# Shorter warm-up of the chunked scan (WARM 56 to 52), with the staging of the first-norm input rows rearranged to match

A Trainium2 kernel in Tile, reviewed for correctness before it was run.

## The reference

~~~python
import numpy as np
import jax
import jax.numpy as jnp
def _softmax(x, axis=-1):
    return jax.nn.softmax(x, axis=axis)
def _gelu(x):
    return jax.nn.gelu(x, approximate=True)
def _silu(x):
    return jax.nn.silu(x)
def _sigmoid(x):
    return jax.nn.sigmoid(x)
def _layernorm(x, axis=-1, eps=1e-05):
    m = jnp.mean(x, axis=axis, keepdims=True)
    v = jnp.var(x, axis=axis, keepdims=True)
    return (x - m) / jnp.sqrt(v + eps)
def _scatter_add(tgt, idx, src, axis=0):
    return tgt.at[idx].add(src)
def _segment_sum(src, seg, n):
    return jax.ops.segment_sum(src, seg, n)
kernel_name = 'mk_adaln_d1_jaxref_r4_bd4b18'
def setup_inputs(seed: int=0):
    np.random.seed(seed)
    _w = jnp.asarray
    def _L0_attn_setup():
        import jax, jax.numpy as jnp
        import numpy as np
        LN_EPS = 1e-05
        key = jax.random.key(seed)
        ks = jax.random.split(key, 4)
        B_, S, D = (32, 256, 256)
        return {'x': jax.random.normal(ks[0], (B_, S, D), dtype=jnp.float32), 'A': jax.random.normal(ks[1], (D, D), dtype=jnp.float32) * 0.01, 'B': jax.random.normal(ks[2], (D, D), dtype=jnp.float32) * 0.01, 'C': jax.random.normal(ks[3], (D, D), dtype=jnp.float32) * 0.01, 'gamma': jnp.ones((D,), dtype=jnp.float32), 'beta': jnp.zeros((D,), dtype=jnp.float32)}
    _L0_attn_in = _L0_attn_setup()
    def _L0_ffn_setup():
        import jax, jax.numpy as jnp
        import numpy as np
        from jax import lax
        T, B, I, M, O = (64, 64, 256, 256, 256)
        def _xavier(key, shape):
            fan_out, fan_in = shape
            limit = float(np.sqrt(6.0 / (fan_in + fan_out)))
            return jax.random.uniform(key, shape, jnp.float32, -limit, limit)
        key = jax.random.key(seed)
        ks = jax.random.split(key, 9)
        x = jax.random.normal(ks[0], (T, B, I), jnp.float32)
        return {'x': x, 'wf': _xavier(ks[1], (M, I)), 'uf': _xavier(ks[2], (M, M)), 'bf': jnp.zeros((M,), jnp.float32), 'wi': _xavier(ks[3], (M, I)), 'ui': _xavier(ks[4], (M, M)), 'bi': jnp.zeros((M,), jnp.float32), 'wc': _xavier(ks[5], (M, I)), 'uc': _xavier(ks[6], (M, M)), 'bc': jnp.zeros((M,), jnp.float32), 'wo': _xavier(ks[7], (O, I)), 'uo': _xavier(ks[8], (O, M)), 'bo': jnp.zeros((O,), jnp.float32), 'in_c': jnp.zeros((M,), jnp.float32)}
    _L0_ffn_in = _L0_ffn_setup()
    _L0_c = _w((lambda *s: np.random.randn(*s).astype(np.float32) * 0.05)(8, 256))
    _L0_wmod = _w((lambda *s: np.random.randn(*s).astype(np.float32) * 0.05)(256, 6 * 256) * 256 ** (-0.5))
    _d = {'L0_attn_x': _L0_attn_in['x'], 'L0_attn_A': _L0_attn_in['A'], 'L0_attn_B': _L0_attn_in['B'], 'L0_attn_C': _L0_attn_in['C'], 'L0_attn_gamma': _L0_attn_in['gamma'], 'L0_attn_beta': _L0_attn_in['beta'], 'L0_ffn_wf': _L0_ffn_in['wf'], 'L0_ffn_uf': _L0_ffn_in['uf'], 'L0_ffn_bf': _L0_ffn_in['bf'], 'L0_ffn_wi': _L0_ffn_in['wi'], 'L0_ffn_ui': _L0_ffn_in['ui'], 'L0_ffn_bi': _L0_ffn_in['bi'], 'L0_ffn_wc': _L0_ffn_in['wc'], 'L0_ffn_uc': _L0_ffn_in['uc'], 'L0_ffn_bc': _L0_ffn_in['bc'], 'L0_ffn_wo': _L0_ffn_in['wo'], 'L0_ffn_uo': _L0_ffn_in['uo'], 'L0_ffn_bo': _L0_ffn_in['bo'], 'L0_ffn_in_c': _L0_ffn_in['in_c'], 'L0_c': _L0_c, 'L0_wmod': _L0_wmod}
    _x0 = _d['L0_attn_x']
    _d['L0_attn_x'] = jax.random.normal(jax.random.fold_in(jax.random.key(seed), 1), (8, 1024, 256), dtype=_x0.dtype)
    del _x0
    return _d
def reference(L0_attn_x, L0_attn_A, L0_attn_B, L0_attn_C, L0_attn_gamma, L0_attn_beta, L0_ffn_wf, L0_ffn_uf, L0_ffn_bf, L0_ffn_wi, L0_ffn_ui, L0_ffn_bi, L0_ffn_wc, L0_ffn_uc, L0_ffn_bc, L0_ffn_wo, L0_ffn_uo, L0_ffn_bo, L0_ffn_in_c, L0_c, L0_wmod):
    def _L0_attn_ref(x, A, B, C, gamma, beta):
        import jax, jax.numpy as jnp
        import numpy as np
        LN_EPS = 1e-05
        batch, seq_len, d = x.shape
        xb = jnp.einsum('bsd,ed->sbe', x, B)
        def step(h, xb_t):
            h = jnp.tanh(h @ A.T + xb_t)
            y = h @ C.T
            return (h, y)
        h0 = jnp.zeros((batch, d), dtype=x.dtype)
        _, ys = jax.lax.scan(step, h0, xb)
        out = jnp.transpose(ys, (1, 0, 2)) + x
        mu = jnp.mean(out, axis=-1, keepdims=True)
        var = jnp.mean(jnp.square(out - mu), axis=-1, keepdims=True)
        return (out - mu) * jax.lax.rsqrt(var + LN_EPS) * gamma + beta
    def _L0_ffn_ref(x, wf, uf, bf, wi, ui, bi, wc, uc, bc, wo, uo, bo, in_c):
        import jax, jax.numpy as jnp
        import numpy as np
        from jax import lax
        T, B, I, M, O = (64, 64, 256, 256, 256)
        def _xavier(key, shape):
            fan_out, fan_in = shape
            limit = float(np.sqrt(6.0 / (fan_in + fan_out)))
            return jax.random.uniform(key, shape, jnp.float32, -limit, limit)
        batch = x.shape[1]
        c0 = jnp.broadcast_to(in_c, (batch, in_c.shape[0]))
        def step(c, xt):
            ft = jax.nn.sigmoid(xt @ wf.T + c @ uf.T + bf)
            it = jax.nn.sigmoid(xt @ wi.T + c @ ui.T + bi)
            gt = jnp.tanh(xt @ wc.T + c @ uc.T + bc)
            c = ft * c + it * gt
            return (c, None)
        c_final, _ = lax.scan(step, c0, x)
        h = jnp.tanh(jnp.einsum('tbi,oi->tbo', x, wo) + c_final @ uo.T + bo)
        return h
    x = L0_attn_x
    mod = (_silu(L0_c) @ L0_wmod).reshape(L0_c.shape[0], 6, 1, -1)
    sa, ca, ga, sb, cb, gb = (mod[:, 0], mod[:, 1], mod[:, 2], mod[:, 3], mod[:, 4], mod[:, 5])
    ga = (2 * (ga >= 0) - 1) * jnp.maximum(jnp.abs(ga), 0.25)
    gb = (2 * (gb >= 0) - 1) * jnp.maximum(jnp.abs(gb), 0.25)
    h = _layernorm(x, axis=-1) * (1 + ca) + sa
    x = x + ga * _L0_attn_ref(h, L0_attn_A, L0_attn_B, L0_attn_C, L0_attn_gamma, L0_attn_beta)
    h = _layernorm(x, axis=-1) * (1 + cb) + sb
    x = x + gb * _L0_ffn_ref(h, L0_ffn_wf, L0_ffn_uf, L0_ffn_bf, L0_ffn_wi, L0_ffn_ui, L0_ffn_bi, L0_ffn_wc, L0_ffn_uc, L0_ffn_bc, L0_ffn_wo, L0_ffn_uo, L0_ffn_bo, L0_ffn_in_c)
    return x
_drawn_inputs = setup_inputs
def setup_inputs(seed=0):
    import zlib
    import numpy as np
    out = dict(_drawn_inputs(seed))
    spreads = {'L0_attn_gamma': (1.0, 0.2),
     'L0_attn_beta': (0.0, 0.36),
     'L0_ffn_bf': (0.0, 0.8),
     'L0_ffn_bi': (0.0, 0.8),
     'L0_ffn_bc': (0.0, 0.657),
     'L0_ffn_bo': (0.0, 0.489),
     'L0_ffn_in_c': (0.0, 0.8)}
    factors = {'L0_attn_A': 8.0,
     'L0_attn_B': 8.0,
     'L0_attn_C': 8.0,
     'L0_ffn_wf': 2.867,
     'L0_ffn_uf': 5.144,
     'L0_ffn_ui': 4.082}
    for name, (base, spread) in spreads.items():
        noise = np.random.default_rng([zlib.crc32(name.encode()), seed]).standard_normal(out[name].shape)
        drawn = base * np.exp(spread * noise) if base else spread * noise
        out[name] = jnp.asarray(drawn.astype(out[name].dtype))
    for name, factor in factors.items():
        out[name] = (out[name] * factor).astype(out[name].dtype)
    return out
~~~

## The kernel before

This version passed the check below.

~~~python
from collections import deque
from contextlib import ExitStack
import concourse.bass as bass
import concourse.tile as tile
from concourse import mybir
from concourse.masks import make_identity
from concourse._compat import with_exitstack
F32 = mybir.dt.float32
I32 = mybir.dt.int32
AF = mybir.ActivationFunctionType
ALU = mybir.AluOpType
AX = mybir.AxisListType
PSUM = bass.MemoryType.PSUM
DRAM = bass.MemoryType.DRAM
P = 128
NB = 8
S = 1024
D = 256
KC = D // P
J = 16
L = S // J
WARM = 56
UNIT = 8
GROUP = 16
NGROUP = L // GROUP
TOL = 2.0 ** -20
EPS = 1e-5
IDLE = 3
FLOOR = 0.25
@with_exitstack
def adaln_kernel(
    ctx: ExitStack,
    tc: tile.TileContext,
    x: bass.AP,
    A: bass.AP,
    B: bass.AP,
    C: bass.AP,
    gamma: bass.AP,
    beta: bass.AP,
    wf: bass.AP,
    uf: bass.AP,
    bf: bass.AP,
    wi: bass.AP,
    ui: bass.AP,
    bi: bass.AP,
    wc: bass.AP,
    uc: bass.AP,
    bc: bass.AP,
    wo: bass.AP,
    uo: bass.AP,
    bo: bass.AP,
    in_c: bass.AP,
    c: bass.AP,
    wmod: bass.AP,
    out: bass.AP,
):
    nc = tc.nc
    ctx.enter_context(tc.manual_schedule())
    const = ctx.enter_context(tc.tile_pool(name="const", bufs=1))
    big = ctx.enter_context(tc.tile_pool(name="big", bufs=1))
    ld = ctx.enter_context(tc.tile_pool(name="ld", bufs=6))
    late = ctx.enter_context(tc.tile_pool(name="late", bufs=1))
    gates_p = ctx.enter_context(tc.tile_pool(name="gates_p", bufs=5))
    cpool = ctx.enter_context(tc.tile_pool(name="cpool", bufs=2))
    small = ctx.enter_context(tc.tile_pool(name="small", bufs=3))
    dram = ctx.enter_context(tc.tile_pool(name="dram", bufs=1, space=DRAM))
    psum = ctx.enter_context(tc.tile_pool(name="psum", bufs=3, space=PSUM))
    def bank(shape, name, tag="mm"):
        n = 1
        for v in shape[1:]:
            n *= v
        t = psum.tile([P, 512], F32, tag=tag, name=name, bufs=2 if tag == "rec" else 3)[: shape[0], :n]
        if len(shape) == 3:
            t = t.rearrange("p (a b) -> p a b", a=shape[1])
        return t
    def rec_bank(wide=False):
        return bank([P, KC, NB * J], "rec", "mm" if wide else "rec")
    def load_tile(name):
        return ld.tile([P, 2, D], F32, tag="ld", name=name)
    T = big.tile([P, KC, NB, L * J], F32, name="T")
    H = big.tile([P, KC, NB, L * J], F32, name="H")
    E = big.tile([P, KC, NB, J + 1], F32, name="E")
    def at_step(s):
        return slice(s * J, (s + 1) * J)
    idle = gates_p.tile([P, 2, D], F32, tag="gate", name="idle")
    nc.vector.memset(idle[:, 0, :], 0.0)
    idle_ps = bank([P, D], "idle_ps", "rec")
    def idle_mm():
        nc.tensor.matmul(idle_ps, idle[:, 0, :P], idle[:, 0, :], start=True, stop=True)
    for _ in range(IDLE):
        idle_mm()
    ident = const.tile([P, P], F32, name="ident")
    make_identity(nc, ident)
    mhalf = const.tile([P, 4], F32, name="mhalf")
    nc.gpsimd.memset(mhalf, -0.5)
    ones = const.tile([P, 1], F32, name="ones")
    nc.gpsimd.memset(ones, 1.0)
    nc.gpsimd.memset(E, 0.0)
    wT = {n: const.tile([P, KC, D], F32, name=f"{n}T") for n in
          ("A", "B", "C", "wf", "uf", "wi", "ui", "wc", "uc", "wo", "uo")}
    bias = {n: const.tile([P, KC], F32, name=f"{n}_col") for n in ("bf", "bi", "bc", "in_c")}
    first = {n: const.tile([P, KC], F32, name=f"{n}_first") for n in ("bf", "bi", "bc")}
    bo_bc = const.tile([P, D], F32, name="bo_bc")
    mods = const.tile([P, 4, NB], F32, name="mods")
    gg = const.tile([P, NB, D], F32, name="gg")
    gbeta = const.tile([P, NB, D], F32, name="gbeta")
    gb = const.tile([P, NB, D], F32, name="gb")
    scT = const.tile([P, KC, NB], F32, name="scT")
    scR = const.tile([P, KC, P], F32, name="scR")
    rows = dram.tile([3, NB * D], F32, name="rows")
    h1_rows = dram.tile([NB, S, D], F32, name="h1_rows")
    def unit_rows(t, b, u):
        return t[b].rearrange("(j s) d -> s j d", j=J)[u * UNIT : (u + 1) * UNIT]
    def by_step(t):
        return t.rearrange("b (j s) d -> (b j) s d", j=J)
    def x_place(u):
        spots = {2: (0, 2), 3: (0, 3), 4: (1, 3)}
        if u in (0, 1):
            return [gates_p.tile([P, 2, D], F32, tag="gate", name=f"x{u}") for _ in range(4)]
        if u in spots:
            k, pair = spots[u]
            t = H[:, k, :, pair * 2 * P : (pair + 1) * 2 * P]
        else:
            t = {5: gg, 6: gbeta, 7: gb}[u]
        return [t[:, :4, :], t[:, 4:, :]]
    def load_mod(col, queue):
        w = load_tile(f"wm_{col}")
        queue.dma_start(w, wmod[:, col * D : (col + 1) * D].rearrange("(k p) j -> p k j", p=P))
        return w
    def load_weight(src, name, queue):
        w = load_tile(f"{name}_nat")
        queue.dma_start(w, src.rearrange("(o p) i -> p o i", p=P))
        return w
    def silu_c():
        pair = load_tile("c_sb")
        c_sb, sig = pair[:NB, 0, :], pair[:NB, 1, :]
        nc.scalar.dma_start(c_sb, c)
        return c_sb, sig
    def silu_t(c_sb, sig):
        nc.scalar.activation(sig, c_sb, AF.Sigmoid)
        nc.vector.tensor_tensor(sig, c_sb, sig, ALU.mult)
        ps = bank([P, KC, NB], "scT_ps")
        for k in range(KC):
            nc.tensor.transpose(ps[:, k, :], sig[:, k * P : (k + 1) * P], ident[:NB, :NB])
        idle_mm()
        nc.vector.tensor_copy(
            scR.rearrange("p k (b j) -> p k b j", b=NB),
            ps.unsqueeze(3).to_broadcast([P, KC, NB, J]),
        )
        nc.scalar.copy(scT, ps)
    def mod_rows(w, i):
        ps = bank([P, D], f"row_ps_{i}", "gate")
        for k in range(KC):
            nc.tensor.matmul(ps, scR[:, k, :], w[:, k, :], start=(k == 0), stop=(k == KC - 1))
        if i == 0:
            nc.scalar.copy(row_mod[:, 0, :], ps)
        else:
            nc.scalar.add(row_mod[:, 1, :], ps, 1.0)
    def mod_cols(w, i, j0):
        ps = bank([P, 2, NB], f"mod_ps_{i}", "gate")
        for o in range(KC):
            for k in range(KC):
                nc.tensor.matmul(
                    ps[:, o, :], w[:, k, o * P : (o + 1) * P], scT[:, k, :],
                    start=(k == 0), stop=(k == KC - 1),
                )
            if o == KC - 1:
                dst = mods[:, j0 + 2 * i : j0 + 2 * i + 2, :]
                if i == 0:
                    nc.scalar.copy(dst, ps)
                else:
                    nc.scalar.add(dst, ps, 1.0)
            yield 4
    def gate_rows(wa, wb, gm):
        ps = bank([NB, 2, D], "gate_ps", "gate")
        for g, w in enumerate((wa, wb)):
            for k in range(KC):
                nc.tensor.matmul(
                    ps[:, g, :], scT[:, k, :], w[:, k, :], start=(k == 0), stop=(k == KC - 1)
                )
        sgn, mag = load_tile("sgn")[:NB, :, :], load_tile("mag")[:NB, :, :]
        nc.vector.tensor_scalar(sgn, ps, 0.0, 2.0, ALU.is_ge, ALU.mult)
        nc.vector.tensor_scalar(sgn, sgn, -1.0, None, ALU.add)
        yield
        nc.vector.tensor_tensor(mag, sgn, ps, ALU.mult)
        yield
        nc.vector.scalar_tensor_tensor(mag, mag, FLOOR, sgn, ALU.max, ALU.mult)
        yield
        for i in range(2):
            nc.vector.tensor_tensor(sgn[:, i, :], mag[:, 0, :], gm[:, i, :], ALU.mult)
        for i, src in enumerate((sgn[:, 0, :], sgn[:, 1, :], mag[:, 1, :])):
            nc.sync.dma_start(rows[i].rearrange("(b d) -> b d", b=NB), src)
    def spread(i):
        dst = (gbeta, gg, gb)[i]
        nc.sync.dma_start(dst.rearrange("p b d -> p (b d)"), rows[(1, 0, 2)[i]].partition_broadcast(P))
    def transposed(name, w, tag, copy=None):
        ps = bank([P, KC, D], f"{name}_ps", tag)
        for k in range(KC):
            for o in range(KC):
                nc.tensor.transpose(
                    ps[:, k, o * P : (o + 1) * P], w[:, o, k * P : (k + 1) * P], ident
                )
            if k == KC - 1:
                (copy or nc.scalar.copy)(wT[name], ps)
            yield 2
    def whole(parts):
        for _ in parts:
            pass
    def first_bias():
        for n, w in (("bf", "uf"), ("bi", "ui"), ("bc", "uc")):
            ps = bank([P, KC], f"{n}_ps", "gate")
            for m in range(KC):
                for k in range(KC):
                    nc.tensor.matmul(
                        ps[:, m : m + 1], wT[w][:, k, m * P : (m + 1) * P],
                        bias["in_c"][:, k : k + 1], start=(k == 0), stop=(k == KC - 1),
                    )
            for m in range(KC):
                nc.scalar.activation(
                    first[n][:, m : m + 1], ps[:, m : m + 1], AF.Identity,
                    bias=bias[n][:, m : m + 1],
                )
            yield 8
    def stats(dst, src, tag):
        st = small.tile([P, 6], F32, tag=f"st{tag}", name=f"st{tag}")
        nc.vector.bn_stats(st, src)
        nc.vector.bn_aggr(dst, st)
    def rstd_of(mv, n, tag):
        v = small.tile([P, n], F32, tag=f"v{tag}", name=f"v{tag}")
        nc.vector.tensor_scalar(v, mv[:, :, 1], EPS, None, ALU.add)
        r = small.tile([P, n], F32, tag=f"r{tag}", name=f"r{tag}", bufs=6)
        nc.gpsimd.tensor_tensor(r, v, mhalf[:, :n], ALU.pow)
        return r
    class FirstNorm:
        def __init__(self, keep=False):
            self.keep, self.tiles, self.ends, self.known, self.tp = keep, [], {}, {}, {}
        def load(self, s0, t):
            n = t.shape[1]
            nc.sync.dma_start(t, by_step(x)[:, s0 : s0 + n, :])
            self.tiles += [(s0 + q, t[:, q, :]) for q in range(n)]
            if self.keep:
                self.ends[s0 + n - 1] = (s0, t)
        def load_unit(self, u):
            for i, t in enumerate(x_place(u)):
                self.load(u * UNIT + i * t.shape[1], t)
        def measure(self, i):
            if i >= len(self.tiles):
                return
            n = 2 if i < UNIT else 4
            if i % n == 0:
                self.mv = small.tile([P, 4, 2], F32, tag="mv1", name="mv1", bufs=6)[:, :n, :]
            stats(self.mv[:, i % n, :], self.tiles[i][1], "1")
            if i % n == n - 1:
                r = rstd_of(self.mv, n, "1")
                for q in range(n):
                    self.known[i - i % n + q] = (self.mv[:, q, 0:1], r[:, q : q + 1])
        def shift(self, i):
            if i >= len(self.tiles):
                return
            row, (m, r) = self.tiles[i][1], self.known.pop(i)
            nc.vector.scalar_tensor_tensor(
                row, row, m, row_mod[:, 1, :], ALU.subtract, ALU.mult
            )
            nc.vector.scalar_tensor_tensor(row, row, r, row_mod[:, 0, :], ALU.mult, ALU.add)
            if self.tiles[i][0] in self.ends:
                s0, t = self.ends[self.tiles[i][0]]
                nc.sync.dma_start(by_step(h1_rows)[:, s0 : s0 + t.shape[1], :], t)
        def turn(self, i):
            if i >= len(self.tiles):
                return
            tp = self.tp[i] = bank([P, KC, P], "tp1", "gate")
            for k in range(KC):
                nc.tensor.transpose(
                    tp[:, k, :], self.tiles[i][1][:, k * P : (k + 1) * P], ident
                )
        def place(self, i):
            if i in self.tp:
                nc.scalar.copy(T[:, :, :, at_step(self.tiles[i][0])], split(self.tp.pop(i)))
    def seed_b(s, wide=False):
        ps = rec_bank(wide)
        for k in range(KC):
            for m in range(KC):
                nc.tensor.matmul(
                    ps[:, m, :], wT["B"][:, k, m * P : (m + 1) * P], T[:, k, :, at_step(s)],
                    start=(k == 0 and m == 0), stop=False, skip_group_check=True,
                )
        return ps
    def seed_h(s):
        ps = rec_bank()
        nc.scalar.copy(split(ps), H[:, :, :, at_step(s)])
        return ps
    def split(ps):
        return ps.rearrange("p k (b j) -> p k b j", b=NB)
    def keep_b(ps, s):
        nc.scalar.copy(H[:, :, :, at_step(s)], split(ps))
    def add_a(ps, src):
        for k in range(KC):
            for m in range(KC):
                nc.tensor.matmul(
                    ps[:, m, :], wT["A"][:, k, m * P : (m + 1) * P], src[:, k, :, :],
                    start=False, stop=(k == KC - 1), skip_group_check=True,
                )
    starts, ends = E[:, :, :, 0:J], E[:, :, :, 1 : J + 1]
    class Sweep:
        def __init__(self, keep, direct=0):
            self.keep, self.direct, self.src, self.ps = keep, direct, starts, {}
        def seed(self, s):
            if s < L and s not in self.ps:
                self.ps[s] = seed_b(s) if s < self.direct else seed_h(s)
        def step(self, s):
            ps = self.ps.pop(s)
            add_a(ps, self.src)
            self.seed(s + 1)
            if self.keep:
                dst = H[:, :, :, at_step(s)]
            elif s == L - 1:
                dst = ends
            else:
                dst = split(load_tile("h")[:, :, : NB * J])
            nc.scalar.activation(dst, split(ps), AF.Tanh)
            self.src = dst
    class Behind:
        def __init__(self):
            self.xt, self.py, self.r3, self.po, self.pre, self.o = {}, {}, {}, {}, {}, {}
            self.ct, self.ut, self.h1 = {}, {}, {}
        def at(self, i):
            g, b = divmod(i, NB)
            return g, b, slice(g * 2 * P, (g + 1) * 2 * P)
        def load(self, i, pool=None):
            g, b, _ = self.at(i)
            for name, to, src in (("xt", self.xt, x), ("h1", self.h1, h1_rows)):
                if pool is None:
                    t = to[i] = load_tile(name)
                else:
                    t = to[i] = pool.tile([P, 2, D], F32, tag="gate", name=name)
                for q in range(2):
                    nc.sync.dma_start(t[:, q, :], unit_rows(src, b, 2 * g + q))
        def add_beta(self, i):
            g, b, _ = self.at(i)
            nc.gpsimd.tensor_tensor(
                self.xt[i], self.xt[i],
                gbeta[:, b, :].unsqueeze(1).to_broadcast([P, 2, D]), ALU.add,
            )
        def project(self, i, halves=(0, 1)):
            g, b, _ = self.at(i)
            py = bank([P, len(halves), D], "py")
            self.py[i, halves] = py
            for n, q in enumerate(halves):
                cq = slice((2 * g + q) * P, (2 * g + q + 1) * P)
                for k in range(KC):
                    nc.tensor.matmul(
                        py[:, n, :], H[:, k, b, cq], wT["C"][:, k, :],
                        start=(k == 0), stop=(k == KC - 1),
                    )
        def norms(self, i, halves=(0, 1)):
            g, b, cols = self.at(i)
            py, xt, h1 = self.py.pop((i, halves)), self.xt[i], self.h1[i]
            n = len(halves)
            nc.vector.tensor_tensor(py, py, h1[:, halves[0] : halves[0] + n, :], ALU.add)
            mv = small.tile([P, 2, 2], F32, tag="mv2", name="mv2")[:, :n, :]
            for m in range(n):
                stats(mv[:, m, :], py[:, m, :], "2")
            r = rstd_of(mv, n, "2")
            for m, q in enumerate(halves):
                nc.vector.scalar_tensor_tensor(
                    T[:, q, b, cols], py[:, m, :], mv[:, m, 0:1], gg[:, b, :],
                    ALU.subtract, ALU.mult,
                )
            mv3 = small.tile([P, 2, 2], F32, tag="mv3", name="mv3")[:, :n, :]
            for m, q in enumerate(halves):
                row = xt[:, q, :] if halves == (0,) else H[:, q, b, cols]
                nc.vector.scalar_tensor_tensor(
                    row, T[:, q, b, cols], r[:, m : m + 1], xt[:, q, :], ALU.mult, ALU.add
                )
                stats(mv3[:, m, :], row, "3")
            r3 = rstd_of(mv3, n, "3")
            nmr = small.tile([P, 2], F32, tag="nmr", name="nmr", bufs=6)[:, :n]
            for m, q in enumerate(halves):
                nc.vector.tensor_scalar(
                    nmr[:, m : m + 1], mv3[:, m, 0:1], r3[:, m : m + 1], -1.0, ALU.mult, ALU.mult
                )
                self.r3[i, q] = (nmr[:, m : m + 1], r3[:, m : m + 1])
        def second_rows(self, i):
            g, b, cols = self.at(i)
            for q in range(2):
                nmr, r3 = self.r3.pop((i, q))
                nc.scalar.activation(
                    T[:, q, b, cols], H[:, q, b, cols], AF.Identity, bias=nmr, scale=r3
                )
        def second(self, i):
            g, b, cols = self.at(i)
            tp = bank([P, KC, 2 * P], "tp2")
            for q in range(2):
                for k in range(KC):
                    nc.tensor.transpose(
                        tp[:, k, q * P : (q + 1) * P],
                        T[:, q, b, g * 2 * P + k * P : g * 2 * P + (k + 1) * P], ident,
                    )
            for k in range(KC):
                nc.scalar.activation(
                    T[:, k, b, cols], tp[:, k, :], AF.Identity,
                    bias=mods[:, k, b : b + 1], scale=mods[:, 2 + k, b : b + 1],
                )
        names = (("i", "wi", "ui", "bi", AF.Sigmoid), ("g", "wc", "uc", "bc", AF.Tanh),
                 ("f", "wf", "uf", "bf", AF.Sigmoid))
        def gates_x(self, i, which):
            g, b, cols = self.at(i)
            for n, w, u, bs, func in (self.names[q] for q in which):
                pre = self.pre[i, n] = bank([P, KC, 2 * P], f"p{n}", "gate")
                for m in range(KC):
                    for k in range(KC):
                        nc.tensor.matmul(
                            pre[:, m, :], wT[w][:, k, m * P : (m + 1) * P], T[:, k, b, cols],
                            start=(m == 0 and k == 0), stop=(b == 0 and k == KC - 1),
                            skip_group_check=True,
                        )
        def gates_c(self, i):
            g, b, cols = self.at(i)
            if b == 0:
                self.ct[g] = cpool.tile([P, KC, 2 * P], F32, tag="c", name="ct")
            ct, act = self.ct[g], {}
            for n, w, u, bs, func in self.names:
                pre = self.pre.pop((i, n))
                if b > 0:
                    for m in range(KC):
                        for k in range(KC):
                            nc.tensor.matmul(
                                pre[:, m, :], wT[u][:, k, m * P : (m + 1) * P], ct[:, k, :],
                                start=False, stop=True, skip_group_check=True,
                            )
                act[n] = gates_p.tile([P, KC, 2 * P], F32, tag="gate", name=f"g{n}")
                col = (first if b == 0 else bias)[bs]
                for m in range(KC):
                    nc.scalar.activation(
                        act[n][:, m, :], pre[:, m, :], func, bias=col[:, m : m + 1]
                    )
            nc.gpsimd.tensor_tensor(act["i"], act["i"], act["g"], ALU.mult)
            if b == 0:
                for m in range(KC):
                    nc.vector.scalar_tensor_tensor(
                        ct[:, m, :], act["f"][:, m, :], bias["in_c"][:, m : m + 1],
                        act["i"][:, m, :], ALU.mult, ALU.add,
                    )
            else:
                nc.vector.tensor_tensor(act["f"], act["f"], ct, ALU.mult)
                nc.vector.tensor_tensor(ct, act["f"], act["i"], ALU.add)
        def last_c(self, g):
            ct = self.ct.pop(g)
            pu = bank([P, 2, D], "pu")
            for q in range(2):
                for k in range(KC):
                    nc.tensor.matmul(
                        pu[:, q, :], ct[:, k, q * P : (q + 1) * P], wT["uo"][:, k, :],
                        start=(k == 0), stop=(k == KC - 1),
                    )
            ut = self.ut[g] = late.tile([P, 2, D], F32, tag="ut", name="ut")
            nc.vector.tensor_tensor(ut, pu, bo_bc.unsqueeze(1).to_broadcast([P, 2, D]), ALU.add)
        def out_mm(self, i, tag="mm", split=False):
            g, b, cols = self.at(i)
            po = self.po[i] = []
            for q in range(2):
                cq = slice((2 * g + q) * P, (2 * g + q + 1) * P)
                if q == 0 or split:
                    new = bank([P, 2, D], "po", tag)
                po.append(new)
                for k in range(KC):
                    nc.tensor.matmul(
                        new[:, q, :], T[:, k, b, cq], wT["wo"][:, k, :],
                        start=(k == 0), stop=(k == KC - 1),
                    )
        def out_add(self, i):
            g, b, cols = self.at(i)
            o = self.o[i] = load_tile("o")
            nc.vector.tensor_tensor(o, self.po.pop(i)[0], self.ut[g], ALU.add)
            nc.scalar.activation(o, o, AF.Tanh)
        def out_tail(self, i):
            g, b, cols = self.at(i)
            o = self.o.pop(i)
            row = gb[:, b, :].unsqueeze(1).to_broadcast([P, 2, D])
            nc.vector.tensor_tensor(o, o, row, ALU.mult)
            nc.gpsimd.tensor_tensor(H[:, :, b, cols], H[:, :, b, cols], o, ALU.add)
            for q in range(2):
                self.store(i, q, nc.sync)
        def store(self, i, q, queue):
            g, b, cols = self.at(i)
            queue.dma_start(unit_rows(out, b, 2 * g + q), H[:, q, b, cols])
        def last_add(self, i):
            g, po = self.at(i)[0], self.po[i]
            for q in (slice(0, 1), slice(1, 2)) if i == NGROUP * NB - 1 else (slice(0, 2),):
                part, more = po[q.start][:, q, :], self.ut[g][:, q, :]
                nc.vector.tensor_tensor(part, part, more, ALU.add)
                nc.scalar.activation(part, part, AF.Tanh)
        def last_mul(self, i):
            g, b, cols = self.at(i)
            po, row = self.po.pop(i), gb[:, b, :].unsqueeze(1)
            if i < NGROUP * NB - 1:
                o = load_tile("o")
                nc.vector.tensor_tensor(o, po[0], row.to_broadcast([P, 2, D]), ALU.mult)
                nc.gpsimd.tensor_tensor(H[:, :, b, cols], H[:, :, b, cols], o, ALU.add)
                self.store(i, 0, nc.sync)
                return
            for q in range(2):
                half = po[q][:, q, :]
                nc.vector.tensor_tensor(half, half, row[:, 0, :], ALU.mult)
                nc.vector.tensor_tensor(H[:, q, b, cols], H[:, q, b, cols], half, ALU.add)
                self.store(i, q, nc.scalar)
        def finish(self, i0):
            n = NGROUP * NB
            tags = ("gate", "rec", "mm")
            for i in range(i0, n + 1):
                if i0 < i < n:
                    self.out_mm(i, tags[(i - i0) % 3], i == n - 1)
                if i < n - 1:
                    self.last_add(i)
                if i > i0 + 1 and i < n - 1:
                    self.store(i - 2, 1, nc.scalar)
                if i > i0:
                    self.last_mul(i - 1)
                if i == n - 1:
                    self.last_add(i)
                    self.store(i - 2, 1, nc.scalar)
                    self.store(i - 1, 1, nc.sync)
        def run(self, sweep=None, make=None, compare=None):
            n = NGROUP * NB
            lag = 3
            steps = deque(range(GROUP, L)) if sweep is not None else ()
            checks = []
            def step():
                if steps:
                    s = steps.popleft()
                    sweep.step(s)
                    if s == L - 1:
                        checks.append(compare())
            def have(i):
                return 0 <= i < n
            if sweep is None:
                self.load(0)
                self.add_beta(0)
            for t in range(n + lag):
                j, o = t - lag, t - lag - NB
                for check in checks:
                    next(check, None)
                later = have(t + 1) and (sweep is None or t + 1 >= lag)
                if later:
                    self.load(t + 1)
                if have(j):
                    self.gates_c(j)
                early = sweep is not None and t < lag
                if not early:
                    if have(t):
                        self.project(t)
                    step()
                else:
                    step()
                    self.project(t, (1,))
                    nc.gpsimd.tensor_copy(H[:, 0, self.at(t)[1], self.at(t)[2]], self.xt[t][:, 0, :])
                    self.norms(t, (1,))
                    step()
                    make(6 if t < lag - 1 else 99)
                    if have(j + 1):
                        self.gates_x(j + 1, (0,))
                    step()
                    if have(t - 1):
                        self.second_rows(t - 1)
                    make(6)
                    if have(j + 1):
                        self.gates_x(j + 1, (1,))
                    step()
                    if have(t - 1):
                        self.second(t - 1)
                    make(4)
                if have(j + 1):
                    self.gates_x(j + 1, (2,) if early else (0, 1, 2))
                if have(t) and not early:
                    self.norms(t)
                wait = j >= 0 and j % NB == 0
                if have(t - 1) and not early:
                    self.second_rows(t - 1)
                    if not wait:
                        self.second(t - 1)
                if have(o):
                    self.out_mm(o)
                    if wait and have(t - 1):
                        self.second(t - 1)
                    self.out_add(o)
                elif wait and have(t - 1):
                    self.second(t - 1)
                if j == n - 1:
                    self.out_mm(o + 1, "gate")
                if have(j) and j % NB == NB - 1:
                    self.last_c(j // NB)
                if have(o - 1):
                    self.out_tail(o - 1)
                if j == n - 1:
                    self.out_tail(o)
                    self.finish(o + 1)
                if later:
                    self.add_beta(t + 1)
                if not early:
                    step()
    c_sb, sig = silu_c()
    norm = FirstNorm(True)
    x1 = x_place(1)
    wm = [load_mod(0, nc.sync), load_mod(1, nc.scalar)]
    norm.load(UNIT, x1[0])
    nat = {"B": load_weight(B, "B", nc.sync)}
    norm.load(UNIT + 2, x1[1])
    nat["A"] = load_weight(A, "A", nc.sync)
    for q in range(2, 4):
        norm.load(UNIT + 2 * q, x1[q])
    nat["C"] = load_weight(C, "C", nc.sync)
    silu_t(c_sb, sig)
    row_mod = late.tile([P, 2, D], F32, tag="ut", name="row_mod")
    for i in range(2):
        norm.measure(i)
    norm.load_unit(2)
    nat["wi"] = load_weight(wi, "wi", nc.sync)
    for i in range(2):
        mod_rows(wm[i], i)
    for n, w in (("wc", wc), ("wf", wf)):
        nat[n] = load_weight(w, n, nc.sync)
    for n in ("B", "A"):
        whole(transposed(n, nat[n], "mm"))
    for n, w in (("ui", ui), ("uc", uc)):
        nat[n] = load_weight(w, n, nc.sync)
    for u in range(3, UNIT):
        norm.load_unit(u)
    def between(*names):
        for n in names:
            whole(transposed(n, nat[n], "rec"))
    for i in range(2):
        norm.shift(i)
        norm.measure(2 + i)
        norm.turn(i)
        if i == 0:
            between("C", "wi")
        norm.place(i)
    def gate_tables():
        wa, wb = load_mod(2, nc.sync), load_mod(5, nc.sync)
        gm = load_tile("gm")[:NB, :, :]
        nc.sync.dma_start(gm[:, 0, :], gamma.partition_broadcast(NB))
        nc.sync.dma_start(gm[:, 1, :], beta.partition_broadcast(NB))
        nc.sync.dma_start(bo_bc, bo.partition_broadcast(P))
        for n, v in (("bf", bf), ("bi", bi), ("bc", bc), ("in_c", in_c)):
            nc.sync.dma_start(bias[n], v.rearrange("(k p) -> p k", p=P))
        yield
        yield
        for _ in gate_rows(wa, wb, gm):
            yield
    def weights():
        todo = [(3, None), (4, None), ("uf", uf), (None, None), ("wo", wo), ("uo", uo)]
        ahead = deque()
        def fetch():
            while todo and len(ahead) < 4:
                n, w = todo.pop(0)
                if n is None:
                    ahead.append((n, None))
                elif w is None:
                    ahead.append((n, load_mod(n, nc.sync)))
                else:
                    ahead.append((n, load_weight(w, n, nc.sync)))
        fetch()
        yield 0
        while ahead:
            n, w = ahead.popleft()
            if n is None:
                parts = first_bias()
            elif n in (3, 4):
                parts = mod_cols(w, n - 3, 0)
            else:
                parts = transposed(n, w, "gate")
            yield from parts
            fetch()
    def make(records):
        while records > 0:
            n = next(made, None)
            if n is None:
                return
            records -= n
    tables, made = gate_tables(), weights()
    def ahead(i):
        norm.shift(i + 4)
        norm.measure(i + 8)
    ps = {}
    for i in range(2):
        s = L - WARM + i
        ps[s] = seed_b(s, True)
        if i == 0:
            src = H[:, :, :, at_step(0)]
            nc.scalar.activation(src, split(ps[s]), AF.Tanh)
        if i == 1:
            norm.place(2)
        keep_b(ps[s], s)
        between(*(("wc", "wf"), ("ui", "uc"))[i])
        norm.shift(i + 2)
        norm.measure(2 * i + 4)
        norm.measure(2 * i + 5)
        if i == 0:
            norm.turn(2)
    sweep = Sweep(True, direct=L - WARM)
    for s in range(L - WARM, L):
        m = s - (L - WARM)
        cur = ps.pop(s)
        if m == 2 * UNIT:
            norm.load_unit(0)
        if m > 0:
            add_a(cur, src)
            src = ends if s == L - 1 else H[:, :, :, at_step(s % (L - WARM))]
            nc.scalar.activation(src, split(cur), AF.Tanh)
        norm.turn(m + 3)
        norm.place(m + 3)
        ahead(m)
        if s + 2 < L:
            ps[s + 2] = seed_b(s + 2, True)
            keep_b(ps[s + 2], s + 2)
        else:
            sweep.seed(s + 2 - L)
        if s >= 33 and s % 3 == 0:
            next(tables, None)
    for _ in tables:
        pass
    behind = Behind()
    for s in range(GROUP):
        sweep.step(s)
        norm.turn(WARM + 3 + s)
        norm.place(WARM + 3 + s)
        ahead(WARM + s)
        if s == 0:
            next(made)
        if s == 5:
            behind.load(0, gates_p)
            behind.load(1, gates_p)
            behind.add_beta(0)
            behind.add_beta(1)
        if s == 1:
            for i in range(3):
                spread(i)
        if s >= UNIT:
            if s in (8, 10, 12):
                behind.project(s // 2 - 4, (0,))
                behind.norms(s // 2 - 4, (0,))
            else:
                make(6)
        if s == 9:
            behind.load(2)
            behind.add_beta(2)
    flag = const.tile([1, 1], I32, name="flag")
    def compare():
        diff, near = load_tile("diff"), load_tile("near")
        diff, near = (
            t.rearrange("p k d -> p (k d)")[:, : KC * NB * J].rearrange("p (a j) -> p a j", j=J)
            for t in (diff, near)
        )
        nc.vector.tensor_tensor(
            diff, H[:, :, :, at_step(L - 1)].rearrange("p k b j -> p (k b) j"),
            E[:, :, :, 1:].rearrange("p k b j -> p (k b) j"), ALU.subtract,
        )
        nc.vector.tensor_scalar(near, diff, TOL, None, ALU.is_le)
        nc.vector.scalar_tensor_tensor(near, diff, -TOL, near, ALU.is_ge, ALU.mult)
        count = small.tile([P, 1], F32, tag="count", name="count")
        nc.vector.tensor_reduce(count, near, AX.XY, ALU.add)
        yield
        total = bank([1, 1], "total")
        nc.tensor.matmul(total, count, ones, start=True, stop=True)
        nc.vector.tensor_scalar(flag, total, float(P * KC * NB * J), None, ALU.not_equal)
    behind.run(sweep, make, compare)
    again = nc.values_load(flag[0:1, 0:1], min_val=0, max_val=1)
    with tc.If(again != 0):
        row_mod = late.tile([P, 2, D], F32, tag="ut", name="row_mod")
        for i in range(2):
            mod_rows(load_mod(i, nc.sync), i)
        for u in range(L // UNIT):
            redo = FirstNorm()
            for q in range(0, UNIT, 2):
                redo.load(u * UNIT + q, load_tile("xs"))
            for i in range(UNIT):
                redo.measure(i)
            for i in range(UNIT):
                redo.shift(i)
                redo.turn(i)
                redo.place(i)
            for s in range(u * UNIT, (u + 1) * UNIT):
                keep_b(seed_b(s), s)
        for keep in (False, True):
            with tc.For_i(0, 1 if keep else J - 1, 1):
                again_sweep = Sweep(keep)
                again_sweep.seed(0)
                for s in range(L):
                    again_sweep.step(s)
        Behind().run()
_INS = ['L0_attn_x', 'L0_attn_A', 'L0_attn_B', 'L0_attn_C', 'L0_attn_gamma', 'L0_attn_beta',
        'L0_ffn_wf', 'L0_ffn_uf', 'L0_ffn_bf', 'L0_ffn_wi', 'L0_ffn_ui', 'L0_ffn_bi',
        'L0_ffn_wc', 'L0_ffn_uc', 'L0_ffn_bc', 'L0_ffn_wo', 'L0_ffn_uo', 'L0_ffn_bo',
        'L0_ffn_in_c', 'L0_c', 'L0_wmod']
_OUTS = [((NB, S, D), 'float32')]
def kernel(**inputs):
    import numpy as _np
    import concourse.bacc as _bacc
    import concourse.tile as _tile
    from concourse import mybir as _mybir
    from concourse.bass_utils import run_bass_kernel_spmd as _run
    nc = _bacc.Bacc("TRN2", target_bir_lowering=False, num_devices=1)
    arrays, args = {}, []
    for name in _INS:
        a = _np.ascontiguousarray(inputs[name])
        arrays[f"in_{name}_dram"] = a
        args.append(nc.dram_tensor(f"in_{name}_dram", a.shape, _mybir.dt.from_np(a.dtype), kind="ExternalInput").ap())
    for i, (shape, dtype) in enumerate(_OUTS):
        dt = _mybir.dt.from_np(_np.dtype(dtype))
        args.append(nc.dram_tensor(f"out_{i}_dram", shape, dt, kind="ExternalOutput").ap())
    with _tile.TileContext(nc) as tc:
        adaln_kernel(tc, *args)
    r = _run(nc, [arrays], core_ids=[0])
    got = tuple(r.results[0][f"out_{i}_dram"] for i in range(len(_OUTS)))
    return got[0]
~~~

## The change

The kernel splits each sequence into 16 chunks of 64 steps, estimates the chunk end states in a warm-up sweep from zero, then runs the true sweep from those estimates and checks that they agree. This version starts the warm-up at step 12 instead of step 8, which saves four serial steps. Steps 12 to 15 are staged in two gate buffers at the start. Steps 8 to 11 are left for later, next to steps 0 to 7, and staged in the two cell-state buffers, which are idle until the gated layer begins.

~~~diff
--- before.py
+++ after.py
@@ -18,9 +18,9 @@
 D = 256
 KC = D // P
 J = 16
 L = S // J
-WARM = 56
+WARM = 52
 UNIT = 8
 GROUP = 16
 NGROUP = L // GROUP
 TOL = 2.0 ** -20
@@ -114,10 +114,12 @@
     def by_step(t):
         return t.rearrange("b (j s) d -> (b j) s d", j=J)
     def x_place(u):
         spots = {2: (0, 2), 3: (0, 3), 4: (1, 3)}
-        if u in (0, 1):
-            return [gates_p.tile([P, 2, D], F32, tag="gate", name=f"x{u}") for _ in range(4)]
+        if u == 0:
+            return [gates_p.tile([P, 2, D], F32, tag="gate", name="x0") for _ in range(4)]
+        if u == 1:
+            return [cpool.tile([P, 2, D], F32, tag="c", name="x1") for _ in range(2)]
         if u in spots:
             k, pair = spots[u]
             t = H[:, k, :, pair * 2 * P : (pair + 1) * 2 * P]
         else:
@@ -599,16 +601,14 @@
                 if not early:
                     step()
     c_sb, sig = silu_c()
     norm = FirstNorm(True)
-    x1 = x_place(1)
+    xs = [gates_p.tile([P, 2, D], F32, tag="gate", name="xs") for _ in range(2)]
     wm = [load_mod(0, nc.sync), load_mod(1, nc.scalar)]
-    norm.load(UNIT, x1[0])
+    norm.load(L - WARM, xs[0])
     nat = {"B": load_weight(B, "B", nc.sync)}
-    norm.load(UNIT + 2, x1[1])
+    norm.load(L - WARM + 2, xs[1])
     nat["A"] = load_weight(A, "A", nc.sync)
-    for q in range(2, 4):
-        norm.load(UNIT + 2 * q, x1[q])
     nat["C"] = load_weight(C, "C", nc.sync)
     silu_t(c_sb, sig)
     row_mod = late.tile([P, 2, D], F32, tag="ut", name="row_mod")
     for i in range(2):
@@ -702,8 +702,9 @@
         m = s - (L - WARM)
         cur = ps.pop(s)
         if m == 2 * UNIT:
             norm.load_unit(0)
+            norm.load_unit(1)
         if m > 0:
             add_a(cur, src)
             src = ends if s == L - 1 else H[:, :, :, at_step(s % (L - WARM))]
             nc.scalar.activation(src, split(cur), AF.Tanh)
~~~

## The check

The check is the build for the chip, then a run in the instruction-level simulator with its race detector on. The run must end, and the outputs must be finite and agree with the reference within bounds. The ways it can end:

A. it passes
B. a data race: two accesses to the same memory (SBUF, PSUM or DRAM) that nothing orders, a PSUM bank conflict among them
C. a semaphore race: a wait that different increments can meet, or an increment or clear that is not ordered with a wait and can change what the wait sees
D. deadlock or hang: instructions wait on each other for ever, whether the build finds the cycle, the simulator stops, or the run times out
E. NaN or inf turns up in an output or on the way
F. wrong values: finite, but they differ from the reference by more than the check allows
G. a read of memory that was never written or still holds another tile's data, or an access out of bounds
H. the build refuses the kernel: no space, an operand or instruction that the hardware rules do not allow, or a check of the builder such as low-precision accumulation
I. the chip stops the program with an error

## The review, before the run

**Row order and coverage.** `L - WARM` is 12. `norm.tiles` now holds steps 12–15 at indices 0–3, 16–63 at 4–51, 0–7 at 52–59 and 8–11 at 60–63. All 64 steps appear once. `measure` groups of two, then four, still close before `shift` pops them. Safe.

**Slots.**
- Gate (5 buffers): `idle` and two `xs`, then four `x0` at m = 16, then four from `behind.load(0/1, gates_p)` at s = 5. The last `x0` row is index 59, turned at s = 4. Safe.
- Tag "c" (2 buffers): the two `x1` tiles are last read by `turn(63)` at s = 8. The first `ct` comes in `behind.run` at t = 3. Shapes match. Safe.
- The `ld` order is unchanged.

**H.** The warm-up ring `at_step(s % (L - WARM))` uses steps 0–11, and `keep_b` uses 12–63. Units 2–4 are staged at columns 512 and up and consumed by m = 24. The first `keep_b` to step 32 is at m = 18, after unit 2 is turned at m = 8. The first to step 48 is at m = 34. Safe.

**PSUM.** `turn` and `place` are still paired on the gate tag. The accumulation flags are unchanged.

**Numerics.** The recurrence contracts, so 52 steps should still meet `TOL`. If they do not, the fallback recomputes.

**h1_rows in DRAM (least trusted).** The writer is `shift`, which stores a tile once its last row is shifted (`if self.tiles[i][0] in self.ends`). In the sweep loop, `ahead(WARM + s)` shifts index `WARM + s + 4`.
- Before: index 63 was step 7, shifted at s = 3. Steps 8–15 had been stored near the start.
- Now: index 61 (step 9) is shifted at s = 5, and index 63 (step 11) at s = 7.

The reader is `if s == 5: behind.load(0, gates_p)`, and the same for item 1. Each loads units 0 and 1 of `h1_rows` through `unit_rows(src, b, 2 * g + q)`. Unit 1 is steps 8–15. At s = 5 steps 8–9 have just been queued for store, but steps 10–11 are not stored until two trips later.

Dependency tracking follows program order. It makes the s = 7 store wait for this load, not the load wait for the store. There is no race to report; the load simply fetches DRAM that nothing has written.

Rows s = 10 and 11 land in partitions 32–63 of `h1[:, 1, :]` for batches 0 and 1. The simulator fills unwritten memory with NaN. `norms(t, (1,))` adds these rows into `py`. `behind.load(2)` at s = 9 is late enough.

**T reused too early (second fault).** `Sweep(True, direct=L - WARM)` now seeds steps 0–11 from T. `sweep.step(s)` seeds s + 1, so steps 10 and 11 are read from T at s = 9 and s = 10.

At s = 8, `behind.norms(0, (0,))` writes `T[:, q, b, cols]`, which is `T[:, 0, 0, 0:256]`: steps 0–15 of batch 0. It therefore overwrites inputs that `seed_b(10)` and `seed_b(11)` still need. With `direct` = 8, the last seed from T was at s = 6, so this write was harmless.

The resulting state error decays by step 63, so `compare` need not notice. Even with zero-filled DRAM, batch 0 would be wrong around those steps.

**Which shows first.** The unwritten read at s = 5 precedes the T overwrite at s = 8. It may be reported as the read itself or as the NaN it delivers.

A 3%, B 2%, C 1%, D 2%, E 39%, F 9%, G 42%, H 1%, I 1%.

Forecast: G

## The result

The version produced NaN or inf.

~~~text
NonfiniteError: h1_rows_128 has 8192 nan elements, 25%
~~~

## The repair

A later version passed the same check. Against the failing version:

~~~diff
--- before.py
+++ after.py
@@ -328,15 +328,16 @@
         def at(self, i):
             g, b = divmod(i, NB)
             return g, b, slice(g * 2 * P, (g + 1) * 2 * P)
-        def load(self, i, pool=None):
+        def load(self, i, halves=(0, 1), pool=None):
             g, b, _ = self.at(i)
             for name, to, src in (("xt", self.xt, x), ("h1", self.h1, h1_rows)):
-                if pool is None:
-                    t = to[i] = load_tile(name)
-                else:
-                    t = to[i] = pool.tile([P, 2, D], F32, tag="gate", name=name)
-                for q in range(2):
-                    nc.sync.dma_start(t[:, q, :], unit_rows(src, b, 2 * g + q))
+                if i not in to:
+                    if pool is None:
+                        to[i] = load_tile(name)
+                    else:
+                        to[i] = pool.tile([P, 2, D], F32, tag="gate", name=name)
+                for q in halves:
+                    nc.sync.dma_start(to[i][:, q, :], unit_rows(src, b, 2 * g + q))
         def add_beta(self, i):
             g, b, _ = self.at(i)
             nc.gpsimd.tensor_tensor(
@@ -728,23 +729,23 @@
         ahead(WARM + s)
         if s == 0:
             next(made)
-        if s == 5:
-            behind.load(0, gates_p)
-            behind.load(1, gates_p)
-            behind.add_beta(0)
-            behind.add_beta(1)
         if s == 1:
             for i in range(3):
                 spread(i)
-        if s >= UNIT:
-            if s in (8, 10, 12):
-                behind.project(s // 2 - 4, (0,))
-                behind.norms(s // 2 - 4, (0,))
-            else:
-                make(6)
-        if s == 9:
+        if s == 5:
+            for i in range(2):
+                behind.load(i, (0,), gates_p)
+        if s == UNIT:
+            for i in range(2):
+                behind.load(i, (1,))
+                behind.add_beta(i)
             behind.load(2)
             behind.add_beta(2)
+        if s in (9, 11, 13):
+            behind.project((s - 9) // 2, (0,))
+            behind.norms((s - 9) // 2, (0,))
+        elif s >= L - WARM:
+            make(6)
     flag = const.tile([1, 1], I32, name="flag")
     def compare():
         diff, near = load_tile("diff"), load_tile("near")
~~~

## Why

**The lines.** The change moves steps 8–11 from the start of the first-norm queue to its end. Tiles 60–63 of `norm.tiles` are now steps 8–11, staged by `norm.load_unit(1)`. `shift` stores a tile to `h1_rows` only once its last row has been shifted: `if self.tiles[i][0] in self.ends`. The reader stayed where it was: `if s == 5:` `behind.load(0, gates_p)`, and the same for item 1.

**Order of events.** In the sweep loop `ahead(WARM + s)` calls `norm.shift(i + 4)`, so trip s shifts tile 52 + s + 4.

- s = 3: tile 59, step 7. Unit 0 is now fully queued for store.
- s = 5: tile 61, step 9. The store of steps 8–9 is issued, and `behind.load` follows in the same trip.
- s = 7: tile 63, step 11. The store of steps 10–11 is issued.

`load` reads both units of a group through `unit_rows(src, b, 2 * g + q)`. With q = 1 that is steps 8–15. Steps 12–15 and 8–9 come earlier in program order, and steps 10–11 come later. For steps 10–11, dependency tracking therefore has no writer for the load to wait on.

**The arithmetic.** One such load covers 16 chunks × 8 steps × 256 = 32768 elements. Two missing steps are 16 × 2 × 256 = 8192, or 25%. The message gives both numbers for `h1_rows`. Had the store of steps 8–9 also been missing, the share would have been 50%.

Before the change, unit 1 came first in the queue. The last step queued was step 7, tile 63, which 56 + s + 4 puts at s = 3. Loading at s = 5 was sound then.

**The repair.** Three pieces remove the fault.

- `for q in halves:` lets a load fetch one unit.
- `behind.load(i, (0,), gates_p)` at s = 5 fetches only unit 0, complete since s = 3.
- `behind.load(i, (1,))` at `s == UNIT` fetches unit 1 one trip after its last store at s = 7.

`if i not in to:` makes the second call fill the same tile rather than take a new one. `add_beta` has to move because it works on both halves of `xt`.

This is a cure: the read now follows its writer in program order, so tracking can make it wait. Moving `behind.load(2)` from s = 9 to s = 8 is not part of it. Nor are the shift of `project`/`norms` to trips 9, 11, 13 and the new `elif s >= L - WARM` bound on `make`. They were not run separately.

**What is not settled.** `direct=L - WARM` is now 12, so `sweep.step(10)` seeds step 11 with `seed_b`, which reads T. `norms(0, (0,))` writes `T[:, q, b, cols]` with q = 0, b = 0, columns 0–255, which include step 11. In the failing version this happens at s = 8, before steps 10 and 11 are seeded.

In the repaired version it happens at s = 9. That spares step 10 but, by reading, still precedes the seed of step 11 for batch 0. The repaired version passed, so the check's bounds absorb the error, or `compare` sent the run through the recomputation under `tc.If(again != 0)`, or this reading is wrong. No run separates these. Starting the first `norms` at s = 10, after `sweep.step(10)`, would put the write behind that seed (not run).

The message also does not say whether the batch 0 or the batch 1 load was the one reported; both have the same count.

## On a chip

Yes, by the code: the load is issued two trips before the store of steps 10–11, so a chip would fetch whatever bytes that DRAM scratch held and feed them to the norms of batches 0 and 1. `compare` looks only at recurrence states, so it would not notice. What the scratch would hold there is not shown, so the result could be finite and wrong rather than NaN.

## The review in hindsight

The review named the cause but chose G, with E three points behind. The deciding step was counting `ahead(WARM + s)` against the fixed trip of the load: "index 63 (step 11) at s = 7", with the reader at s = 5. The same count gives the message's 25%.

What fell short is the choice between the two ends in "It may be reported as the read itself or as the NaN it delivers": naming both was right, putting G first was not. The review had already written that "The simulator fills unwritten memory with NaN". `h1_rows` is an F32 DRAM tile; its unwritten rows belong to no earlier tile. What the load meets there is NaN, which is case E.

The second fault, the early overwrite of T, agrees with the code, but the run stopped before it could show. The shown repair does not clearly remove it, and the repaired version passed.

## What to carry to other kernels

When a change reorders the producers of a DRAM scratch, recompute for every consumer pinned to a literal loop trip the trip in which its last row is stored. Dependency tracking orders a load only behind stores that come earlier in program order; a load placed too early reads whatever the scratch held before, which here was never written. The share of NaN in the message can be turned back into a count of missing rows, which together with the order of the stores helps to find the late one.
